# Attention plus top-2 MoE layer for 16 batches in raw Bass: a software-pipelined attention phase over rotating PSUM banks, then an expert phase that reuses the probability buffers

A Trainium2 kernel in raw Bass, reviewed for correctness before it was run.

## The reference

~~~python
import numpy as np
import jax
import jax.numpy as jnp
def _softmax(x, axis=-1):
    return jax.nn.softmax(x, axis=axis)
def _gelu(x):
    return jax.nn.gelu(x, approximate=True)
def _silu(x):
    return jax.nn.silu(x)
def _sigmoid(x):
    return jax.nn.sigmoid(x)
def _layernorm(x, axis=-1, eps=1e-05):
    m = jnp.mean(x, axis=axis, keepdims=True)
    v = jnp.var(x, axis=axis, keepdims=True)
    return (x - m) / jnp.sqrt(v + eps)
def _scatter_add(tgt, idx, src, axis=0):
    return tgt.at[idx].add(src)
def _segment_sum(src, seg, n):
    return jax.ops.segment_sum(src, seg, n)
kernel_name = 'mk_prb_d1_jaxref_r8_d171fb'
def setup_inputs(seed: int=0):
    np.random.seed(seed)
    _w = jnp.asarray
    def _L0_attn_setup():
        import jax, jax.numpy as jnp
        import numpy as np
        D_MODEL = 128
        N_HEADS = 16
        N_KV = 4
        HEAD_DIM = D_MODEL // N_HEADS
        SEQ = 256
        BATCH = 2
        CAP = 50.0
        EPS = 1e-05
        THETA = 10000.0
        def _rms_norm(x, eps=EPS):
            return x * jax.lax.rsqrt(jnp.mean(jnp.square(x), axis=-1, keepdims=True) + eps)
        def _rope_cos_sin(seq_len, head_dim, theta=THETA):
            inv_freq = 1.0 / theta ** (jnp.arange(0, head_dim, 2, dtype=jnp.float32) / head_dim)
            freqs = jnp.arange(seq_len, dtype=jnp.float32)[:, None] * inv_freq[None, :]
            return (jnp.cos(freqs)[None, :, None, :], jnp.sin(freqs)[None, :, None, :])
        def _apply_rope(x, cos, sin):
            d = x.shape[-1] // 2
            x1, x2 = (x[..., :d], x[..., d:])
            return jnp.concatenate([x1 * cos - x2 * sin, x2 * cos + x1 * sin], axis=-1).astype(x.dtype)
        key = jax.random.key(seed)
        ks = jax.random.split(key, 5)
        s = 0.02
        return {'x': jax.random.normal(ks[0], (BATCH, SEQ, D_MODEL), dtype=jnp.float32), 'w_q': jax.random.normal(ks[1], (D_MODEL, N_HEADS * HEAD_DIM), dtype=jnp.float32) * s, 'w_k': jax.random.normal(ks[2], (D_MODEL, N_KV * HEAD_DIM), dtype=jnp.float32) * s, 'w_v': jax.random.normal(ks[3], (D_MODEL, N_KV * HEAD_DIM), dtype=jnp.float32) * s, 'w_o': jax.random.normal(ks[4], (N_HEADS * HEAD_DIM, D_MODEL), dtype=jnp.float32) * s}
    _L0_attn_in = _L0_attn_setup()
    def _L0_ffn_setup():
        import jax, jax.numpy as jnp
        import numpy as np
        B, S, D, F, E = (2, 256, 128, 512, 8)
        LN_EPS = 1e-05
        def _layer_norm(x, gamma, beta):
            mu = jnp.mean(x, axis=-1, keepdims=True)
            var = jnp.mean(jnp.square(x - mu), axis=-1, keepdims=True)
            return (x - mu) * jax.lax.rsqrt(var + LN_EPS) * gamma + beta
        key = jax.random.key(seed)
        ks = jax.random.split(key, 8)
        def xavier(k, shape):
            fan_in, fan_out = (shape[-1], shape[-2])
            a = jnp.sqrt(6.0 / (fan_in + fan_out))
            return jax.random.uniform(k, shape, jnp.float32, -a, a)
        return {'tgt': jax.random.normal(ks[0], (B, S, D), jnp.float32), 'Wr': xavier(ks[1], (E, D)), 'br': jnp.zeros((E,), jnp.float32), 'W1': xavier(ks[2], (E, F, D)), 'b1': jnp.zeros((E, F), jnp.float32), 'W2': xavier(ks[3], (E, D, F)), 'b2': jnp.zeros((E, D), jnp.float32), 'gamma': jnp.ones((D,), jnp.float32), 'beta': jnp.zeros((D,), jnp.float32)}
    _L0_ffn_in = _L0_ffn_setup()
    _d = {'L0_attn_x': _L0_attn_in['x'], 'L0_attn_w_q': _L0_attn_in['w_q'], 'L0_attn_w_k': _L0_attn_in['w_k'], 'L0_attn_w_v': _L0_attn_in['w_v'], 'L0_attn_w_o': _L0_attn_in['w_o'], 'L0_ffn_Wr': _L0_ffn_in['Wr'], 'L0_ffn_br': _L0_ffn_in['br'], 'L0_ffn_W1': _L0_ffn_in['W1'], 'L0_ffn_b1': _L0_ffn_in['b1'], 'L0_ffn_W2': _L0_ffn_in['W2'], 'L0_ffn_b2': _L0_ffn_in['b2'], 'L0_ffn_gamma': _L0_ffn_in['gamma'], 'L0_ffn_beta': _L0_ffn_in['beta']}
    _x0 = _d['L0_attn_x']
    _d['L0_attn_x'] = jax.random.normal(jax.random.fold_in(jax.random.key(seed), 1), (16, 512, 128), dtype=_x0.dtype)
    del _x0
    return _d
def reference(L0_attn_x, L0_attn_w_q, L0_attn_w_k, L0_attn_w_v, L0_attn_w_o, L0_ffn_Wr, L0_ffn_br, L0_ffn_W1, L0_ffn_b1, L0_ffn_W2, L0_ffn_b2, L0_ffn_gamma, L0_ffn_beta):
    def _L0_attn_ref(x, w_q, w_k, w_v, w_o):
        import jax, jax.numpy as jnp
        import numpy as np
        D_MODEL = 128
        N_HEADS = 16
        N_KV = 4
        HEAD_DIM = D_MODEL // N_HEADS
        SEQ = 256
        BATCH = 2
        CAP = 50.0
        EPS = 1e-05
        THETA = 10000.0
        def _rms_norm(x, eps=EPS):
            return x * jax.lax.rsqrt(jnp.mean(jnp.square(x), axis=-1, keepdims=True) + eps)
        def _rope_cos_sin(seq_len, head_dim, theta=THETA):
            inv_freq = 1.0 / theta ** (jnp.arange(0, head_dim, 2, dtype=jnp.float32) / head_dim)
            freqs = jnp.arange(seq_len, dtype=jnp.float32)[:, None] * inv_freq[None, :]
            return (jnp.cos(freqs)[None, :, None, :], jnp.sin(freqs)[None, :, None, :])
        def _apply_rope(x, cos, sin):
            d = x.shape[-1] // 2
            x1, x2 = (x[..., :d], x[..., d:])
            return jnp.concatenate([x1 * cos - x2 * sin, x2 * cos + x1 * sin], axis=-1).astype(x.dtype)
        B, S, _ = x.shape
        q = (x @ w_q).reshape(B, S, N_HEADS, HEAD_DIM)
        k = (x @ w_k).reshape(B, S, N_KV, HEAD_DIM)
        v = (x @ w_v).reshape(B, S, N_KV, HEAD_DIM)
        q = _rms_norm(q)
        k = _rms_norm(k)
        cos, sin = _rope_cos_sin(S, HEAD_DIM)
        q = _apply_rope(q, cos, sin)
        k = _apply_rope(k, cos, sin)
        rep = N_HEADS // N_KV
        k = jnp.repeat(k, rep, axis=2)
        v = jnp.repeat(v, rep, axis=2)
        scores = jnp.einsum('bqhd,bkhd->bhqk', q, k) / np.sqrt(HEAD_DIM).astype(np.float32)
        scores = jnp.tanh(scores.astype(jnp.float32) / CAP) * CAP
        causal = jnp.tril(jnp.ones((S, S), dtype=bool))
        scores = jnp.where(causal[None, None], scores, -jnp.inf)
        probs = jax.nn.softmax(scores, axis=-1)
        y = jnp.einsum('bhqk,bkhd->bqhd', probs, v).reshape(B, S, N_HEADS * HEAD_DIM)
        return y @ w_o
    def _L0_ffn_ref(tgt, Wr, br, W1, b1, W2, b2, gamma, beta):
        import jax, jax.numpy as jnp
        import numpy as np
        B, S, D, F, E = (2, 256, 128, 512, 8)
        LN_EPS = 1e-05
        def _layer_norm(x, gamma, beta):
            mu = jnp.mean(x, axis=-1, keepdims=True)
            var = jnp.mean(jnp.square(x - mu), axis=-1, keepdims=True)
            return (x - mu) * jax.lax.rsqrt(var + LN_EPS) * gamma + beta
        logits = jnp.einsum('bsd,ed->bse', tgt, Wr) + br
        top_v, top_i = jax.lax.top_k(logits, 2)
        top_w = jax.nn.softmax(top_v, axis=-1)
        n_exp = logits.shape[-1]
        router_w = jnp.sum(jax.nn.one_hot(top_i, n_exp, dtype=top_w.dtype) * top_w[..., None], axis=-2)
        h = jnp.einsum('bsd,efd->bsef', tgt, W1) + b1
        h = jax.nn.relu(h)
        o = jnp.einsum('bsef,edf->bsed', h, W2) + b2
        tgt2 = jnp.einsum('bsed,bse->bsd', o, router_w)
        return _layer_norm(tgt + tgt2, gamma, beta)
    x = L0_attn_x
    xn = _layernorm(x, axis=-1)
    x = x + _L0_attn_ref(xn, L0_attn_w_q, L0_attn_w_k, L0_attn_w_v, L0_attn_w_o) + _L0_ffn_ref(xn, L0_ffn_Wr, L0_ffn_br, L0_ffn_W1, L0_ffn_b1, L0_ffn_W2, L0_ffn_b2, L0_ffn_gamma, L0_ffn_beta)
    return x
_drawn_inputs = setup_inputs
def setup_inputs(seed=0):
    import zlib
    import numpy as np
    out = dict(_drawn_inputs(seed))
    spreads = {'L0_ffn_br': (0.0, 0.1),
     'L0_ffn_b1': (0.0, 0.1),
     'L0_ffn_b2': (0.0, 0.1),
     'L0_ffn_gamma': (1.0, 0.2),
     'L0_ffn_beta': (0.0, 0.1)}
    factors = {'L0_attn_w_q': 8.0, 'L0_attn_w_k': 8.0, 'L0_attn_w_v': 8.0, 'L0_attn_w_o': 8.0}
    for name, (base, spread) in spreads.items():
        noise = np.random.default_rng([zlib.crc32(name.encode()), seed]).standard_normal(out[name].shape)
        drawn = base * np.exp(spread * noise) if base else spread * noise
        out[name] = jnp.asarray(drawn.astype(out[name].dtype))
    for name, factor in factors.items():
        out[name] = (out[name] * factor).astype(out[name].dtype)
    return out
~~~

## The kernel

A first version; none has passed the check yet.

The kernel computes x + attention(layernorm(x)) + moe_ffn(layernorm(x)) for 16 batches of 512 tokens, with x and the normalised x resident in SBUF. Attention is pipelined over batches: scores use an eight-term bf16 split of q and k, tanh and exp run on ScalarE, causal masks on GpSimd, and the transposes and projections of neighbouring batches share three PSUM banks numbered by a running index. When attention has drained, the probability buffers are reused for the expert weights and scratch. A second loop over batches then does routing, the eight experts, the final layer norm and the store.

~~~python
import numpy as np
import concourse.bass as bass
from concourse import mybir
from contextlib import ExitStack
BATCH, SEQ, D = 16, 512, 128
HEADS, KV, HD = 16, 4, 8
REP = HEADS // KV
E, F = 8, 512
P = 128
T = SEQ // P
FC = F // P
QK = (HEADS + KV) * HD
QKV = QK + KV * HD
CAP, EPS, THETA = 50.0, 1e-5, 10000.0
TERMS = 8
ROWS = TERMS * HD
SLOT = 1024
MASKS = 7
SLOTS = 5
def diag_slots():
    place = {}
    for pair in range(2):
        first, second = (0, 1) if pair == 0 else (3, 4)
        for a in range(2):
            h = 2 * pair + a
            place[h, 0] = first * SLOT + 512 * a
            place[h, 1] = second * SLOT + 512 * a
            place[h, 3] = second * SLOT + 512 * a + 384
            place[h, 2] = 2 * SLOT + 512 * pair + 256 * a
    return place
PLACE = diag_slots()
def build_program(nc, x, w_q, w_k, w_v, w_o, b1t, w1t, w2t, wrt, br, b2, gamma, beta, rope, out):
    f32 = mybir.dt.float32
    bf16 = mybir.dt.bfloat16
    ALU = mybir.AluOpType
    ACT = mybir.ActivationFunctionType
    X = mybir.AxisListType.X
    ctx = ExitStack()
    with ctx:
        def sb(name, shape, dt=f32):
            return ctx.enter_context(nc.sbuf_tensor(name, shape, dt))
        def sem(name):
            return ctx.enter_context(nc.semaphore(name))
        x_res = sb("x_res", [P, BATCH * T * D])
        xn_all = sb("xn_all", [P, BATCH * T * D])
        w_qkv = sb("w_qkv", [P, QKV])
        w_out = sb("w_out", [P, D])
        cos2 = sb("cos2", [P, T, HEADS + KV, HD])
        sin2 = sb("sin2", [P, T, HEADS + KV, HD])
        ident = sb("ident", [P, P])
        ident_b = sb("ident_b", [P, P], bf16)
        minus_half = sb("minus_half", [P, T * (HEADS + KV)])
        xn = sb("xn", [P, T, D])
        xnT = sb("xnT", [P, T * P])
        stats = sb("stats", [P, T, 6])
        mv = sb("mv", [P, T, 2])
        var_eps = sb("var_eps", [P, T])
        rstd = sb("rstd", [P, T])
        qk = sb("qk", [P, T, HEADS + KV, HD])
        qk_a = sb("qk_a", [P, T, HEADS + KV, HD])
        qk_b = sb("qk_b", [P, T, HEADS + KV, HD])
        ms = sb("ms", [P, T * (HEADS + KV)])
        rms = sb("rms", [P, T * (HEADS + KV)])
        part1 = sb("part1", [P, T, HEADS + KV, HD], bf16)
        part2 = sb("part2", [P, T, HEADS + KV, HD], bf16)
        part3 = sb("part3", [P, T, HEADS + KV, HD], bf16)
        q_rows = sb("q_rows", [P, T, HEADS, TERMS, HD], bf16)
        k_rows = sb("k_rows", [P, T, KV, 2, TERMS, HD], bf16)
        qT = [sb(f"qT{i}", [P, HEADS // 2, SEQ], bf16) for i in range(2)]
        kT = [sb(f"kT{i}", [P, KV, 2, SEQ], bf16) for i in range(2)]
        v_aug = [sb(f"v_aug{i}", [P, T, KV, 32]) for i in range(2)]
        probs = [sb(f"probs{i}", [P, SLOTS * SLOT]) for i in range(2)]
        y_raw = [sb(f"y_raw{i}", [P, SEQ]) for i in range(2)]
        den = [sb(f"den{i}", [P, T * REP]) for i in range(2)]
        y_tok = sb("y_tok", [P, T, HEADS * HD])
        yT = sb("yT", [P, T * P])
        w1_sb = sb("w1_sb", [P, E * F])
        w2_sb = probs[1][:, 1024:5120].rearrange("p (k d) -> p k d", d=D)
        b1_sb = sb("b1_sb", [P, E * FC])
        b2_sb = probs[0][:, 0:E * D].rearrange("p (e d) -> p e d", e=E)
        gb = probs[0][:, 1024:1280].rearrange("p (e d) -> p e d", e=2)
        wr_sb = sb("wr_sb", [P, E])
        br_sb = sb("br_sb", [P, E])
        iota_e = sb("iota_e", [P, E])
        lg = sb("lg", [P, T, E])
        m8 = sb("m8", [P, T, 8])
        i8 = sb("i8", [P, T, 8], mybir.dt.uint32)
        i8f = sb("i8f", [P, T, 2])
        d21 = sb("d21", [P, T])
        e21 = sb("e21", [P, T])
        w12 = sb("w12", [P, T, 2])
        oh = sb("oh", [P, 2, T, E])
        rw = sb("rw", [P, T, E])
        zero1 = sb("zero1", [P, 1])
        ob = probs[0][:, 1536:2048].rearrange("p (t d) -> p t d", t=T)
        u = probs[0][:, 2048:2560].rearrange("p (t d) -> p t d", t=T)
        fin = [probs[0][:, 2560:3072].rearrange("p (t d) -> p t d", t=T)]
        hT = [probs[1][:, 0:512], probs[1][:, 512:1024]]
        ps_score = [ctx.enter_context(nc.psum_tensor(f"ps_score{i}", [P, SLOT], f32)) for i in range(2)]
        ps_y = ctx.enter_context(nc.psum_tensor("ps_y", [P, SEQ], f32))
        ps_misc = [ctx.enter_context(nc.psum_tensor(f"ps_misc{i}", [P, 512], f32)) for i in range(3)]
        ps_h = [ps_score[i // 2][:, 512 * (i % 2):512 * (i % 2) + 512] for i in range(4)]
        fw_loaded = sem("fw_loaded")
        g_loaded = sem("g_loaded")
        x_loaded = [sem(f"x_loaded{i}") for i in range(2)]
        w_loaded = sem("w_loaded")
        consts_made = sem("consts_made")
        var_ready, rstd_ready = sem("var_ready"), sem("rstd_ready")
        xn_ready = sem("xn_ready")
        misc_full, misc_free = sem("misc_full"), sem("misc_free")
        qk_ready, sq_ready = sem("qk_ready"), sem("sq_ready")
        ms_ready, rms_ready = sem("ms_ready"), sem("rms_ready")
        qkn_ready, rope_ready, rope_step = sem("qkn_ready"), sem("rope_ready"), sem("rope_step")
        rows_ready, split_ready = sem("rows_ready"), sem("split_ready")
        score_full, score_free = sem("score_full"), sem("score_free")
        exp_done, mask_done = sem("exp_done"), sem("mask_done")
        pv_done, y_free = sem("pv_done"), sem("y_free")
        den_ready, dve_stat = sem("den_ready"), sem("dve_stat")
        kT_half = sem("kT_half")
        dve_tick, pool_tick = sem("dve_tick"), sem("pool_tick")
        xn_copied = sem("xn_copied")
        attn_done = sem("attn_done")
        f_xn, f_xT_full, f_xT_free, f_lg_full = sem("f_xn"), sem("f_xT_full"), sem("f_xT_free"), sem("f_lg_full")
        f_h_full, f_h_free, f_relu = sem("f_h_full"), sem("f_h_free"), sem("f_relu")
        f_o_full, f_o_free, f_chain = sem("f_o_full"), sem("f_o_free"), sem("f_chain")
        f_exp, f_top = sem("f_exp"), sem("f_top")
        f_varr, f_rstd, f_out, f_stored = sem("f_varr"), sem("f_rstd"), sem("f_out"), [sem(f"f_stored{i}") for i in range(2)]
        PRE = 9
        BODY = 15
        LACK = 4
        def misc_index(b, k):
            if b is None:
                return k
            return PRE - LACK + BODY * b + k if not isinstance(b, int) or b > 0 else PRE + k
        def misc_bank(b, k):
            return (misc_index(None, k) if b is None else misc_index(0, k) if isinstance(b, int) and b == 0
                    else PRE - LACK + k) % 3
        class Misc:
            def __init__(self, eng, b):
                self.eng, self.b, self.k = eng, b, 0
            def fill(self):
                n = misc_index(self.b, self.k)
                bank = ps_misc[misc_bank(self.b, self.k)]
                if not isinstance(n, int) or n >= 3:
                    self.eng.wait_ge(misc_free, n - 2)
                self.k += 1
                return bank
            def drain(self):
                bank = ps_misc[misc_bank(self.b, self.k)]
                self.eng.wait_ge(misc_full, misc_index(self.b, self.k) + 1)
                self.k += 1
                return bank
        block = ctx.enter_context(nc.Block())
        def batches(eng, body):
            body(0, 0)
            with eng.Fori(0, BATCH // 2 - 1) as i:
                body(i * 2 + 1, 1)
                body(i * 2 + 2, 0)
            body(BATCH - 1, 1)
        def is_first(b):
            return isinstance(b, int) and b == 0
        def is_last(b):
            return isinstance(b, int) and b == BATCH - 1
        @block.sync
        def _(sp):
            def load(b, par):
                sp.dma_start(x_res[:, bass.ds(b * (T * D), T * D)].rearrange("p (t d) -> p t d", t=T),
                             x[bass.ds(b, 1), :, :].rearrange("o (t p) d -> p (o t) d", p=P)).then_inc(x_loaded[par], 16)
            for b in range(2):
                load(b, b)
            with sp.Fori(1, BATCH // 2) as i:
                b = i * 2
                for par in range(2):
                    sp.wait_ge(x_loaded[par], b * 8)
                    load(b + par, par)
            sp.wait_ge(x_loaded[0], 16 * (BATCH // 2))
            sp.wait_ge(x_loaded[1], 16 * (BATCH // 2))
            with sp.Fori(0, BATCH) as b:
                sp.wait_ge(f_out, b + 1)
                sp.dma_start(out[bass.ds(b, 1), :, :].rearrange("o (t p) d -> p (o t) d", p=P),
                             fin[0][:, :, :]).then_inc(f_stored[0], 16)
            sp.wait_ge(f_stored[0], 16 * BATCH)
        @block.gpsimd
        def _(pool):
            nc.gpsimd.memset(ident[:, :], 0.0).then_inc(consts_made, 1)
            nc.gpsimd.memset(minus_half[:, :], -0.5).then_inc(consts_made, 1)
            for i in range(2):
                nc.gpsimd.memset(v_aug[i][:, :, :, :], 0.0).then_inc(consts_made, 1)
                nc.gpsimd.memset(kT[i][:, :, :, :], 0.0).then_inc(consts_made, 1)
            pool.wait_ge(consts_made, 6)
            for i in range(2):
                nc.gpsimd.memset(v_aug[i][:, :, :, HD:HD + 1], 1.0).then_inc(consts_made, 1)
            nc.gpsimd.affine_select(out=ident[:, :], in_=ident[:, :], compare_op=ALU.not_equal, fill=1.0, base=0,
                                    pattern=[[-1, P]], channel_multiplier=1).then_inc(consts_made, 1)
            pool.wait_ge(consts_made, 9)
            nc.gpsimd.tensor_copy(ident_b[:, :], ident[:, :]).then_inc(consts_made, 1)
            pool.dma_start(w_qkv[:, 0:HEADS * HD], w_q).then_inc(w_loaded, 16)
            pool.dma_start(w_qkv[:, HEADS * HD:QK], w_k).then_inc(w_loaded, 16)
            pool.dma_start(w_qkv[:, QK:QKV], w_v).then_inc(w_loaded, 16)
            pool.dma_start(w_out[:, :], w_o).then_inc(w_loaded, 16)
            pool.dma_start(cos2[:, :, :, :], rope[0].rearrange("(t p) h d -> p t h d", p=P)).then_inc(w_loaded, 16)
            pool.dma_start(sin2[:, :, :, :], rope[1].rearrange("(t p) h d -> p t h d", p=P)).then_inc(w_loaded, 16)
            pool.wait_ge(w_loaded, 96)
            def ln_rstd(b):
                pool.wait_ge(var_ready, b + 1)
                nc.gpsimd.tensor_tensor(rstd[:, :], var_eps[:, :], minus_half[:, 0:T], ALU.pow).then_inc(rstd_ready, 1)
            def copy_xn(b):
                pool.wait_ge(xn_ready, b * 4 + 4)
                nc.gpsimd.tensor_copy(xn_all[:, bass.ds(b * (T * D), T * D)],
                                      xn[:, :, :].rearrange("p t d -> p (t d)")).then_inc(xn_copied, 1)
            def square(b):
                pool.wait_ge(qk_ready, 4 * b + 4)
                nc.gpsimd.tensor_tensor(qk_a[:, :, :, :], qk[:, :, :, :], qk[:, :, :, :], ALU.mult).then_inc(sq_ready, 1)
            def rms_factor(b):
                pool.wait_ge(ms_ready, 2 * b + 2)
                nc.gpsimd.tensor_tensor(rms[:, :], ms[:, :], minus_half[:, :], ALU.pow).then_inc(rms_ready, 1)
            def rotate(b):
                pool.wait_ge(qkn_ready, b + 1)
                nc.gpsimd.tensor_tensor(qk_a[:, :, :, :], qk[:, :, :, :], cos2[:, :, :, :], ALU.mult).then_inc(rope_step, 1)
                for half in range(2):
                    o = HD // 2 * half
                    s = HD // 2 * (1 - half)
                    nc.gpsimd.tensor_tensor(
                        qk_b[:, :, :, o:o + 4].rearrange("p t h d -> p (t h) d"),
                        qk[:, :, :, s:s + 4].rearrange("p t h d -> p (t h) d"),
                        sin2[:, :, :, o:o + 4].rearrange("p t h d -> p (t h) d"), ALU.mult).then_inc(rope_step, 1)
                pool.wait_ge(rope_step, 3 * b + 3)
                nc.gpsimd.tensor_tensor(qk_a[:, :, :, :], qk_a[:, :, :, :], qk_b[:, :, :, :], ALU.add).then_inc(rope_ready, 1)
            def mask(b, g, par, unit):
                n = b * 4 + g
                pool.wait_ge(exp_done, n * 2 + (unit + 1))
                pool.sem_inc(pool_tick, 1)
                buf = probs[g % 2]
                slots = (0, 1) if unit == 0 else (2, 3, 4)
                for s in slots:
                    v = buf[:, s * SLOT:(s + 1) * SLOT]
                    if s == 2:
                        parts = [v.rearrange("p (a c) -> p a c", c=2 * P)[:, :, 0:P]]
                    elif s in (0, 3):
                        parts = [v.rearrange("p (a c) -> p a c", c=4 * P)[:, :, 0:P]]
                    else:
                        parts = [v.rearrange("p (a c) -> p a c", c=4 * P)[:, :, i * P:(i + 1) * P] for i in (0, 3)]
                    for part in parts:
                        nc.gpsimd.affine_select(out=part, in_=part, compare_op=ALU.is_ge, fill=0.0, base=0,
                                                pattern=[[0, part.shape[1]], [1, P]], channel_multiplier=-1)\
                            .then_inc(mask_done, 1)
            ln_rstd(0)
            copy_xn(0)
            square(0)
            rms_factor(0)
            rotate(0)
            def body(b, par):
                last = is_last(b)
                if not last:
                    ln_rstd(b + 1)
                    copy_xn(b + 1)
                for g in range(KV):
                    if g == 1 and not last:
                        square(b + 1)
                        rms_factor(b + 1)
                    mask(b, g, par, 0)
                    if g == 1 and not last:
                        rotate(b + 1)
                    mask(b, g, par, 1)
            batches(pool, body)
            pool.wait_ge(pv_done, BATCH * KV)
            nc.gpsimd.iota(iota_e[:, :], pattern=[[1, E]], base=0, channel_multiplier=0, allow_small_or_imprecise_dtypes=True).then_inc(consts_made, 1)
            pool.wait_ge(consts_made, 11)
            pool.dma_start(w1_sb[:, :], w1t).then_inc(fw_loaded, 16)
            pool.dma_start(w2_sb[:, :, :], w2t).then_inc(fw_loaded, 16)
            pool.dma_start(b1_sb[:, :], b1t).then_inc(fw_loaded, 16)
            pool.dma_start(wr_sb[:, :], wrt).then_inc(fw_loaded, 16)
            pool.dma_start(br_sb[:, :], br.rearrange("(o e) -> o e", o=1).broadcast_to([P, E])).then_inc(fw_loaded, 16)
            pool.dma_start(b2_sb[:, :, :], b2.rearrange("(o e) d -> o e d", o=1).broadcast_to([P, E, D])).then_inc(fw_loaded, 16)
            pool.dma_start(gb[:, 0, :], gamma.rearrange("(o e) -> o e", o=1).broadcast_to([P, D])).then_inc(g_loaded, 16)
            pool.dma_start(gb[:, 1, :], beta.rearrange("(o e) -> o e", o=1).broadcast_to([P, D])).then_inc(g_loaded, 16)
            with pool.Fori(0, BATCH) as b:
                pool.wait_ge(f_varr, b + 1)
                nc.gpsimd.tensor_tensor(rstd[:, :], var_eps[:, :], minus_half[:, 0:T], ALU.pow).then_inc(f_rstd, 1)
        @block.scalar
        def _(act):
            def tanh(b, g, k):
                n = b * 4 + g
                act.wait_ge(score_full, n * SLOTS + (k + 1))
                if k == 0 and not (is_first(b) and g < 2):
                    act.wait_ge(pv_done, n - 1)
                nc.scalar.activation(probs[g % 2][:, k * SLOT:(k + 1) * SLOT], ps_score[(SLOTS * g + k) % 2][:, :],
                                     ACT.Tanh, scale=1.0 / (CAP * HD ** 0.5)).then_inc(score_free, 1)
            def exp(b, g, k0, k1):
                act.wait_ge(score_free, (b * 4 + g) * SLOTS + k1)
                v = probs[g % 2][:, k0 * SLOT:k1 * SLOT]
                nc.scalar.activation(v, v, ACT.Exp, scale=CAP).then_inc(exp_done, 1)
            def body(b, par):
                for g in range(KV):
                    tanh(b, g, 0)
                    tanh(b, g, 1)
                    exp(b, g, 0, 2)
                    tanh(b, g, 2)
                    tanh(b, g, 3)
                    tanh(b, g, 4)
                    exp(b, g, 2, SLOTS)
            batches(act, body)
            with act.Fori(0, BATCH) as b:
                act.wait_ge(f_top, b + 1)
                nc.scalar.activation(e21[:, :], d21[:, :], ACT.Exp).then_inc(f_exp, 1)
                for e in range(E):
                    for c in range(FC):
                        k = e * FC + c
                        act.wait_ge(f_h_full, b * (E * FC) + (k + 1))
                        if k >= 2:
                            act.wait_ge(f_h_free, b * (E * FC) + (k - 1))
                        nc.scalar.activation(hT[k % 2][:, :], ps_h[k % 4], ACT.Relu,
                                             bias=b1_sb[:, k:k + 1]).then_inc(f_relu, 1)
        @block.tensor
        def _(pe):
            pe.wait_ge(consts_made, 10)
            def scores(b, g, par, k):
                j = (b * 4 + g) * SLOTS + k
                if not (is_first(b) and SLOTS * g + k < 2):
                    pe.wait_ge(score_free, j - 1)
                dst = ps_score[(SLOTS * g + k) % 2]
                for (h, i), at in sorted(PLACE.items(), key=lambda it: it[1]):
                    if at // SLOT != k:
                        continue
                    head = REP * g + h
                    at -= k * SLOT
                    n = SEQ - P * i
                    last = nc.tensor.matmul(dst[:, at:at + n], kT[par][:, g, head % 2, i * P:(i + 1) * P],
                                            qT[par][:, head // 2, i * P:SEQ], start=(at % 512 == 0), stop=True,
                                            skip_group_check=True)
                last.then_inc(score_full, 1)
            def pv(b, g, par):
                n = b * 4 + g
                pe.wait_ge(mask_done, n * MASKS + MASKS)
                if not (is_first(b) and g == 0):
                    pe.wait_ge(y_free, n)
                for i in range(T):
                    for h in range(REP):
                        at = PLACE[h, i]
                        last = nc.tensor.matmul(ps_y[32 * h:32 * h + 32, i * P:SEQ], v_aug[par][:, i, g, :],
                                                probs[g % 2][:, at:at + SEQ - P * i], start=(i == 0), stop=(i == T - 1),
                                                skip_group_check=True)
                last.then_inc(pv_done, 1)
            def y_transpose(misc, b, g):
                pe.wait_ge(y_free, b * 4 + (g + 1))
                bank = misc.fill()
                for t in range(T):
                    last = nc.tensor.transpose(bank[:, t * P:(t + 1) * P], y_raw[g % 2][:, t * P:(t + 1) * P], ident[:, :])
                last.then_inc(misc_full, 1)
            def y_tok_transpose(misc, k_n):
                pe.wait_ge(misc_free, misc_index(*k_n) + 1)
                bank = misc.fill()
                for t in range(T):
                    last = nc.tensor.transpose(bank[:, t * P:(t + 1) * P], y_tok[:, t, :], ident[:, :])
                last.then_inc(misc_full, 1)
            def out_proj(misc, b, k_yT):
                pe.wait_ge(misc_free, misc_index(*k_yT) + 1)
                bank = misc.fill()
                for t in range(T):
                    last = nc.tensor.matmul(bank[:, t * P:(t + 1) * P], yT[:, t * P:(t + 1) * P], w_out[:, :],
                                            start=(t == 0), stop=True, skip_group_check=True)
                last.then_inc(misc_full, 1)
            def xn_transpose(misc, b):
                pe.wait_ge(xn_ready, b * 4 + 4)
                bank = misc.fill()
                for t in range(T):
                    last = nc.tensor.transpose(bank[:, t * P:(t + 1) * P], xn[:, t, :], ident[:, :])
                last.then_inc(misc_full, 1)
            def qkv(misc, k_xT):
                pe.wait_ge(misc_free, misc_index(*k_xT) + 1)
                for half in range(2):
                    bank = misc.fill()
                    for u in range(2):
                        t = 2 * half + u
                        last = nc.tensor.matmul(bank[:, u * QKV:(u + 1) * QKV], xnT[:, t * P:(t + 1) * P], w_qkv[:, :],
                                                start=(u == 0), stop=True, skip_group_check=True)
                    last.then_inc(misc_full, 1)
            def k_transpose(misc, b, which):
                pe.wait_ge(rows_ready, b * 9 + 9)
                bank = misc.fill()[:, :].bitcast(bf16)
                for u in range(2):
                    for t in range(T):
                        at = (u * T + t) * P
                        last = nc.tensor.transpose(bank[:, at:at + P],
                                                   k_rows[:, t, 2 * which + u, :, :, :].rearrange("p v r d -> p (v r d)"),
                                                   ident_b[:, :])
                last.then_inc(misc_full, 1)
            def q_transpose(misc, b, t):
                bank = misc.fill()[:, :].bitcast(bf16)
                for j in range(HEADS // 2):
                    last = nc.tensor.transpose(bank[:, j * P:(j + 1) * P],
                                               q_rows[:, t, 2 * j:2 * j + 2, :, :].rearrange("p h r d -> p (h r d)"),
                                               ident_b[:, :])
                last.then_inc(misc_full, 1)
            misc = Misc(pe, None)
            pe.wait_ge(w_loaded, 96)
            xn_transpose(misc, 0)
            qkv(misc, (None, 0))
            for which in range(2):
                k_transpose(misc, 0, which)
            for t in range(T):
                q_transpose(misc, 0, t)
            def body(b, par):
                misc = Misc(pe, b)
                first, last = is_first(b), is_last(b)
                for g in range(KV):
                    if g == 0:
                        pe.wait_ge(misc_free, misc_index(b, 0))
                    scores(b, g, par, 0)
                    scores(b, g, par, 1)
                    if g == 0:
                        if not first:
                            y_transpose(misc, b - 1, 2)
                        if not last:
                            k_x = (b, misc.k)
                            xn_transpose(misc, b + 1)
                    if g == 1 and not first:
                        k_n = (b, misc.k)
                        y_transpose(misc, b - 1, 3)
                    if g == 2:
                        if not first:
                            k_y = (b, misc.k)
                            y_tok_transpose(misc, k_n)
                        y_transpose(misc, b, 0)
                    if g == 3:
                        if not first:
                            out_proj(misc, b - 1, k_y)
                        y_transpose(misc, b, 1)
                        if not last:
                            for t in range(1, T):
                                q_transpose(misc, b + 1, t)
                    scores(b, g, par, 2)
                    scores(b, g, par, 3)
                    if g > 0:
                        pv(b, g - 1, par)
                    elif not first:
                        pv(b - 1, KV - 1, 1 - par)
                    scores(b, g, par, 4)
                    if not last:
                        if g == 0:
                            qkv(misc, k_x)
                        if g == 2:
                            k_transpose(misc, b + 1, 0)
                            k_transpose(misc, b + 1, 1)
                            q_transpose(misc, b + 1, 0)
                return misc
            batches(pe, body)
            b = BATCH - 1
            misc = Misc(pe, b)
            misc.k = BODY - PRE
            pv(b, KV - 1, 1)
            y_transpose(misc, b, 2)
            k_n = (b, misc.k)
            y_transpose(misc, b, 3)
            k_y = (b, misc.k)
            y_tok_transpose(misc, k_n)
            out_proj(misc, b, k_y)
            pe.wait_ge(attn_done, 1)
            pe.wait_ge(fw_loaded, 96)
            with pe.Fori(0, BATCH) as b:
                pe.wait_ge(f_xn, b + 1)
                for t in range(T):
                    last = nc.tensor.transpose(ps_misc[0][:, t * P:(t + 1) * P], xn[:, t, :], ident[:, :])
                last.then_inc(f_xT_full, 1)
                pe.wait_ge(f_xT_free, b + 1)
                for t in range(T):
                    last = nc.tensor.matmul(ps_misc[1][:, t * E:(t + 1) * E], xnT[:, t * P:(t + 1) * P], wr_sb[:, :],
                                            start=(t == 0), stop=True, skip_group_check=True)
                last.then_inc(f_lg_full, 1)
                def second(k):
                    e, c = k // FC, k % FC
                    pe.wait_ge(f_relu, b * (E * FC) + (k + 1))
                    if c == 0:
                        pe.wait_ge(f_o_free, b * E + e)
                    for t in range(T):
                        last = nc.tensor.matmul(ps_y[:, t * P:(t + 1) * P], hT[k % 2][:, t * P:(t + 1) * P],
                                                w2_sb[:, e * FC + c, :], start=(t == 0 and c == 0), stop=(c == FC - 1),
                                                skip_group_check=True)
                    last.then_inc(f_h_free, 1)
                for k in range(E * FC):
                    nc.tensor.matmul(ps_h[k % 4], w1_sb[:, k * P:(k + 1) * P], xnT[:, :], start=True, stop=True).then_inc(f_h_full, 1)
                    if k >= 1:
                        second(k - 1)
                second(E * FC - 1)
        @block.vector
        def _(dve):
            dve.wait_ge(consts_made, 10)
            def copy_out(bank, dst):
                return nc.vector.tensor_copy(dst, bank).then_inc(misc_free, 1)
            def layer_norm(b, par):
                dve.wait_ge(x_loaded[par], b * 8 + (16 if par == 0 else 8))
                for t in range(T):
                    nc.vector.bn_stats(stats[:, t, :], x_res[:, bass.ds(b * (T * D) + t * D, D)]).then_inc(dve_stat, 1)
                dve.wait_ge(dve_stat, b * 8 + 4)
                dve.sem_inc(dve_tick, 1)
                for t in range(T):
                    nc.vector.bn_aggr(mv[:, t, :], stats[:, t, :]).then_inc(dve_stat, 1)
                dve.wait_ge(dve_stat, b * 8 + 8)
                nc.vector.tensor_scalar(var_eps[:, :], mv[:, :, 1], EPS, None, ALU.add).then_inc(var_ready, 1)
                dve.wait_ge(rstd_ready, b + 1)
                if not is_first(b):
                    dve.wait_ge(xn_copied, b)
                for t in range(T):
                    nc.vector.tensor_scalar(xn[:, t, :], x_res[:, bass.ds(b * (T * D) + t * D, D)],
                                            mv[:, t, 0:1], rstd[:, t:t + 1], ALU.subtract, ALU.mult).then_inc(xn_ready, 1)
            def drain_xT(misc):
                copy_out(misc.drain()[:, :], xnT[:, :])
            def drain_qkv(misc, b, par):
                for half in range(2):
                    bank = misc.drain()[:, 0:2 * QKV].rearrange("p (u c) -> p u c", u=2)
                    nc.vector.tensor_copy(
                        qk[:, 2 * half:2 * half + 2, :, :].rearrange("p u h d -> p u (h d)"), bank[:, :, 0:QK]).then_inc(qk_ready, 1)
                    for u in range(2):
                        done = nc.vector.tensor_copy(
                            v_aug[par][:, 2 * half + u, :, 0:HD],
                            bank[:, u, QK:QKV].rearrange("p (g d) -> p g d", g=KV))
                        if u == 0:
                            done.then_inc(qk_ready, 1)
                    done.then_inc(misc_free, 1)
            def rms_norm(b):
                dve.wait_ge(sq_ready, b + 1)
                nc.vector.tensor_reduce(ms[:, :], qk_a[:, :, :, :].rearrange("p t h d -> p (t h) d"), X, ALU.add).then_inc(ms_ready, 1)
                dve.wait_ge(ms_ready, 2 * b + 1)
                nc.vector.tensor_scalar(ms[:, :], ms[:, :], 1.0 / HD, EPS, ALU.mult, ALU.add).then_inc(ms_ready, 1)
            def rms_scale(b):
                dve.wait_ge(rms_ready, b + 1)
                v = qk[:, :, :, :].rearrange("p t h d -> p (t h) d")
                nc.vector.tensor_tensor(v, v, rms[:, :].unsqueeze(2).broadcast_to([P, T * (HEADS + KV), HD]), ALU.mult).then_inc(qkn_ready, 1)
            def split(b):
                dve.wait_ge(rope_ready, b + 1)
                nc.vector.tensor_copy(part1[:, :, :, :], qk_a[:, :, :, :]).then_inc(split_ready, 1)
                dve.wait_ge(split_ready, 4 * b + 1)
                nc.vector.tensor_tensor(qk_b[:, :, :, :], qk_a[:, :, :, :], part1[:, :, :, :], ALU.subtract).then_inc(split_ready, 1)
                dve.wait_ge(split_ready, 4 * b + 2)
                nc.vector.tensor_copy(part2[:, :, :, :], qk_b[:, :, :, :]).then_inc(split_ready, 1)
                dve.wait_ge(split_ready, 4 * b + 3)
                nc.vector.tensor_tensor(part3[:, :, :, :], qk_b[:, :, :, :], part2[:, :, :, :], ALU.subtract).then_inc(split_ready, 1)
                dve.wait_ge(split_ready, 4 * b + 4)
                for n, part in enumerate((part1, part2, part3)):
                    c = len(range(n, TERMS, 3))
                    for var in range(2):
                        nc.vector.tensor_copy(
                            k_rows[:, :, :, var, n:TERMS:3, :],
                            part[:, :, HEADS:HEADS + KV, :].unsqueeze(3).broadcast_to([P, T, KV, c, HD])).then_inc(rows_ready, 1)
                    c = min(3, TERMS - 3 * n)
                    nc.vector.tensor_copy(
                        q_rows[:, :, :, 3 * n:3 * n + c, :],
                        part[:, :, 0:HEADS, :].unsqueeze(3).broadcast_to([P, T, HEADS, c, HD])).then_inc(rows_ready, 1)
            def drain_k(misc, par, which):
                bank = misc.drain()[:, :].bitcast(bf16).rearrange("p (u c) -> p u c", u=2)
                nc.vector.tensor_copy(kT[par][0:ROWS, 2 * which:2 * which + 2, 0, :], bank[0:ROWS]).then_inc(kT_half, 1)
                nc.vector.tensor_copy(kT[par][ROWS:P, 2 * which:2 * which + 2, 1, :], bank[ROWS:P]).then_inc(misc_free, 1)
            def drain_q(misc, par, t):
                bank = misc.drain()[:, :].bitcast(bf16).rearrange("p (j c) -> p j c", c=P)
                copy_out(bank, qT[par][:, :, t * P:(t + 1) * P])
            def take_y(b, g):
                dve.wait_ge(pv_done, b * 4 + (g + 1))
                nc.vector.tensor_copy(y_raw[g % 2][:, :], ps_y[:, :]).then_inc(y_free, 1)
            def normalise(misc, b, g):
                n = b * 4 + g
                bank = misc.drain()[:, :].rearrange("p (th c) -> p th c", c=32)
                nc.vector.reciprocal(den[g % 2][:, :], bank[:, :, HD]).then_inc(den_ready, 1)
                dve.wait_ge(den_ready, n + 1)
                nc.vector.tensor_tensor(
                    y_tok[:, :, g * REP * HD:(g + 1) * REP * HD].rearrange("p t (h d) -> p t h d", d=HD),
                    bank[:, :, 0:HD].rearrange("p (t h) d -> p t h d", t=T),
                    den[g % 2][:, :].rearrange("p (t h) -> p t h", t=T).unsqueeze(3).broadcast_to([P, T, REP, HD]),
                    ALU.mult).then_inc(misc_free, 1)
            def add_out(misc, b):
                bank = misc.drain()
                v = x_res[:, bass.ds(b * (T * D), T * D)]
                nc.vector.tensor_tensor(v, v, bank[:, :], ALU.add).then_inc(misc_free, 1)
            misc = Misc(dve, None)
            layer_norm(0, 0)
            drain_xT(misc)
            drain_qkv(misc, 0, 0)
            rms_norm(0)
            rms_scale(0)
            split(0)
            drain_k(misc, 0, 0)
            drain_k(misc, 0, 1)
            for t in range(T):
                drain_q(misc, 0, t)
            def body(b, par):
                misc = Misc(dve, b)
                first, last = is_first(b), is_last(b)
                if not first:
                    normalise(misc, b - 1, 2)
                if not last:
                    layer_norm(b + 1, 1 - par)
                    drain_xT(misc)
                if not first:
                    take_y(b - 1, 3)
                if not last:
                    drain_qkv(misc, b + 1, 1 - par)
                if not first:
                    normalise(misc, b - 1, 3)
                if not last:
                    rms_norm(b + 1)
                    rms_scale(b + 1)
                take_y(b, 0)
                if not last:
                    split(b + 1)
                if not first:
                    copy_out(misc.drain()[:, :], yT[:, :])
                normalise(misc, b, 0)
                take_y(b, 1)
                if not last:
                    drain_k(misc, 1 - par, 0)
                    drain_k(misc, 1 - par, 1)
                    drain_q(misc, 1 - par, 0)
                if not first:
                    add_out(misc, b - 1)
                normalise(misc, b, 1)
                if not last:
                    for t in range(1, T):
                        drain_q(misc, 1 - par, t)
                take_y(b, 2)
            batches(dve, body)
            b = BATCH - 1
            misc = Misc(dve, b)
            misc.k = BODY - PRE
            take_y(b, 3)
            normalise(misc, b, 2)
            normalise(misc, b, 3)
            copy_out(misc.drain()[:, :], yT[:, :])
            add_out(misc, b)
            dve.wait_ge(misc_free, PRE + BODY * BATCH)
            dve.wait_ge(fw_loaded, 96)
            dve.wait_ge(g_loaded, 32)
            nc.vector.memset(zero1[:, :], 0.0).then_inc(attn_done, 1)
            dve.wait_ge(attn_done, 1)
            chain = [0]
            with dve.Fori(0, BATCH) as b:
                chain[0] = 0
                N_CHAIN = 64
                def link(ins):
                    chain[0] += 1
                    ins.then_inc(f_chain, 1)
                    dve.wait_ge(f_chain, b * N_CHAIN + chain[0])
                    dve.sem_inc(dve_tick, 1)
                xb = xn_all[:, bass.ds(b * (T * D), T * D)]
                nc.vector.tensor_copy(xn[:, :, :].rearrange("p t d -> p (t d)"), xb).then_inc(f_xn, 1)
                dve.wait_ge(f_xT_full, b + 1)
                nc.vector.tensor_copy(xnT[:, :], ps_misc[0][:, :]).then_inc(f_xT_free, 1)
                dve.wait_ge(f_lg_full, b + 1)
                link(nc.vector.tensor_tensor(lg[:, :, :], ps_misc[1][:, 0:T * E].rearrange("p (t e) -> p t e", e=E),
                                             br_sb[:, :].unsqueeze(1).broadcast_to([P, T, E]), ALU.add))
                for t in range(T):
                    link(nc.vector.max(m8[:, t, :], lg[:, t, :]))
                for t in range(T):
                    link(nc.vector.max_index(i8[:, t, :], m8[:, t, :], lg[:, t, :]))
                link(nc.vector.tensor_copy(i8f[:, :, :], i8[:, :, 0:2]))
                nc.vector.tensor_tensor(d21[:, :], m8[:, :, 1], m8[:, :, 0], ALU.subtract).then_inc(f_top, 1)
                dve.wait_ge(f_exp, b + 1)
                link(nc.vector.tensor_scalar(w12[:, :, 0], e21[:, :], 1.0, None, ALU.add))
                link(nc.vector.reciprocal(w12[:, :, 0], w12[:, :, 0]))
                link(nc.vector.tensor_tensor(w12[:, :, 1], e21[:, :], w12[:, :, 0], ALU.mult))
                for j in range(2):
                    link(nc.vector.tensor_tensor(oh[:, j, :, :], iota_e[:, :].unsqueeze(1).broadcast_to([P, T, E]),
                                                 i8f[:, :, j:j + 1].broadcast_to([P, T, E]), ALU.is_equal))
                    link(nc.vector.tensor_tensor(oh[:, j, :, :], oh[:, j, :, :],
                                                 w12[:, :, j:j + 1].broadcast_to([P, T, E]), ALU.mult))
                link(nc.vector.tensor_tensor(rw[:, :, :], oh[:, 0, :, :], oh[:, 1, :, :], ALU.add))
                for e in range(E):
                    dve.wait_ge(f_h_free, b * (E * FC) + (e + 1) * FC)
                    nc.vector.tensor_tensor(ob[:, :, :], ps_y[:, :].rearrange("p (t d) -> p t d", t=T),
                                            b2_sb[:, e, :].unsqueeze(1).broadcast_to([P, T, D]), ALU.add).then_inc(f_o_free, 1)
                    dve.wait_ge(f_o_free, b * E + (e + 1))
                    for t in range(T):
                        ins = nc.vector.scalar_tensor_tensor(u[:, t, :], ob[:, t, :], rw[:, t, e:e + 1],
                                                             xn[:, t, :] if e == 0 else u[:, t, :], ALU.mult, ALU.add)
                        if t < T - 1:
                            ins.then_inc(f_chain, 1)
                            chain[0] += 1
                        else:
                            link(ins)
                for t in range(T):
                    link(nc.vector.bn_stats(stats[:, t, :], u[:, t, :]))
                for t in range(T):
                    link(nc.vector.bn_aggr(mv[:, t, :], stats[:, t, :]))
                nc.vector.tensor_scalar(var_eps[:, :], mv[:, :, 1], EPS, None, ALU.add).then_inc(f_varr, 1)
                dve.wait_ge(f_rstd, b + 1)
                for t in range(T):
                    link(nc.vector.tensor_scalar(u[:, t, :], u[:, t, :], mv[:, t, 0:1], rstd[:, t:t + 1], ALU.subtract, ALU.mult))
                link(nc.vector.tensor_tensor(u[:, :, :], u[:, :, :], gb[:, 0, :].unsqueeze(1).broadcast_to([P, T, D]), ALU.mult))
                link(nc.vector.tensor_tensor(u[:, :, :], u[:, :, :], gb[:, 1, :].unsqueeze(1).broadcast_to([P, T, D]), ALU.add))
                dve.wait_ge(f_stored[0], b * 16)
                nc.vector.tensor_tensor(fin[0][:, :, :].rearrange("p t d -> p (t d)"), u[:, :, :].rearrange("p t d -> p (t d)"), x_res[:, bass.ds(b * (T * D), T * D)], ALU.add).then_inc(f_out, 1)
                assert chain[0] == N_CHAIN, chain[0]
def kernel(**inputs):
    import concourse.bacc as bacc
    from concourse.bass_utils import run_bass_kernel_spmd
    nc = bacc.Bacc("TRN2", target_bir_lowering=False, num_devices=1)
    get = {n: np.asarray(a) for n, a in inputs.items()}
    inv_freq = (1.0 / THETA ** (np.arange(0, HD, 2, dtype=np.float32) / np.float32(HD))).astype(np.float32)
    angle = np.arange(SEQ, dtype=np.float32)[:, None] * inv_freq[None, :]
    cos, sin = np.cos(angle), np.sin(angle)
    rope = np.stack([np.concatenate([cos, cos], 1), np.concatenate([-sin, sin], 1)])
    rope = np.broadcast_to(rope[:, :, None, :], (2, SEQ, HEADS + KV, HD))
    laid = {
        "x": get["L0_attn_x"],
        "w_q": get["L0_attn_w_q"], "w_k": get["L0_attn_w_k"], "w_v": get["L0_attn_w_v"], "w_o": get["L0_attn_w_o"],
        "b1t": get["L0_ffn_b1"].reshape(E * FC, P).T,
        "w1t": get["L0_ffn_W1"].transpose(2, 0, 1).reshape(D, E * F),
        "w2t": get["L0_ffn_W2"].transpose(0, 2, 1).reshape(E * FC, P, D).transpose(1, 0, 2),
        "wrt": get["L0_ffn_Wr"].T,
        "br": get["L0_ffn_br"], "b2": get["L0_ffn_b2"], "gamma": get["L0_ffn_gamma"], "beta": get["L0_ffn_beta"],
        "rope": rope.astype(np.float32),
    }
    laid = {n: np.ascontiguousarray(a) for n, a in laid.items()}
    args = {n: nc.dram_tensor(f"in_{n}", a.shape, mybir.dt.from_np(a.dtype), kind="ExternalInput").ap() for n, a in laid.items()}
    out = nc.dram_tensor("out_0", (BATCH, SEQ, D), mybir.dt.float32, kind="ExternalOutput").ap()
    build_program(nc, out=out, **args)
    r = run_bass_kernel_spmd(nc, [{f"in_{n}": a for n, a in laid.items()}], core_ids=[0])
    return r.results[0]["out_0"]
~~~

## The check

The check is the build for the chip, then a run in the instruction-level simulator with its race detector on. The run must end, and the outputs must be finite and agree with the reference within bounds. The ways it can end:

A. it passes
B. a data race: two accesses to the same memory (SBUF, PSUM or DRAM) that nothing orders, a PSUM bank conflict among them
C. a semaphore race: a wait that different increments can meet, or an increment or clear that is not ordered with a wait and can change what the wait sees
D. deadlock or hang: instructions wait on each other for ever, whether the build finds the cycle, the simulator stops, or the run times out
E. NaN or inf turns up in an output or on the way
F. wrong values: finite, but they differ from the reference by more than the check allows
G. a read of memory that was never written or still holds another tile's data, or an access out of bounds
H. the build refuses the kernel: no space, an operand or instruction that the hardware rules do not allow, or a check of the builder such as low-precision accumulation
I. the chip stops the program with an error

## The review, before the run

**Misc banks, the running index.** PE fills `ps_misc`, DVE drains it, and `misc_full`/`misc_free` order the two.
- The prologue makes 9 fills: xn 1, qkv 2, k 2, q 4.
- Body 0 makes 11, since it lacks two y transposes, `y_tok` and `out_proj`.
- Bodies 1 to 14 make 15 each, 210 in all.
- Body 15 makes 6 and the tail makes 4.

The sum is 9 + 11 + 210 + 6 + 4 = 240. The other count agrees: each batch needs 9 fills for its q/k/v and 6 for its output, and 15 × 16 = 240. `misc_index(15, 9)` = 5 + 225 + 9 = 239, so the last drain brings the count to 240.

Each drain adds exactly one to `misc_free`. `copy_out`, `normalise` and `add_out` add one each. `drain_k` adds one on its second copy, because the first goes to `kT_half`. `drain_qkv` adds one per half. Nothing else increments it. The fill order on PE matches the drain order on DVE in the first, middle and last bodies.

**The hand-over to the expert phase.** After the tail's `add_out`, DVE runs `dve.wait_ge(misc_free, PRE + BODY * BATCH)`. That is 9 + 240 = 249, and the semaphore stops at 240. The prologue's 9 are already inside BODY × BATCH, because the last body skips exactly those 9 fills.

DVE therefore never reaches the memset that increments `attn_done`. PE stays at `pe.wait_ge(attn_done, 1)`, ACT at `f_top`, GpSimd at `f_varr` and SP at `f_out`. No later instruction can supply the missing nine. This line deserves the least trust; `BODY * BATCH` would be the reachable value.

**What could fail earlier, in the attention phase:**
- `ps_score`: PE waits for `score_free` at j-1, so the tanh two slots back has finished. Slot parity holds because a batch has 20 slots.
- `probs`: tanh waits `pv_done` at n-1, exp waits its tanhs, masks wait `exp_done`, and pv waits 7 masks per group (3 + 4). Safe.
- `ps_y` and `y_raw`: pv waits `y_free` at n. Each `take_y` comes after the `normalise` that proves the older transpose was read. Safe.
- `xn`, `xnT`, `qk_a`, `qk_b`, `k_rows`, `q_rows`, `v_aug`, `kT`, `qT`: each reuse is ordered through `xn_copied`, `misc_full`, `qk_ready`, `qkn_ready`, `rope_ready` or `pv_done`.
- `x_loaded`: one DMA in flight per semaphore. The DVE values 8b+16 (even) and 8b+8 (odd) are right.
- Written bits: `start=(at % 512 == 0)` hits the first matmul of each bank. In pv, `start=(i == 0)` covers all 512 columns of each quadrant. The Trainium skill's page "PSUM — Partial Sum Buffer" says later matmuls overwrite where bits are clear, so this works.
- Engine cycles: following the bodies in order on all engines shows no circular wait before the tail.

**Space.** SBUF comes to about 205,300 bytes per partition. The skill's "SBUF — State Buffer" page gives about 208 KiB usable, so it fits. PSUM uses 4 + 1 + 3 = 8 banks.

**Expert phase, if it were reached.** The loads into `probs` follow `pv_done` ≥ 64. The chain count is 18 + 32 + 14 = 64 and matches `N_CHAIN`. `ps_h`, `hT`, `ps_y` and `fin` are each guarded across trips.

**Numerics.** The eight split terms, rope signs, mask direction, top-2 weights and layer norms match the reference. Normalised scores stay below about 2.9, so exp is safe.

**Remaining doubt.** The build could object to an operand form, such as the 32-column output at partition 96 or a four-level broadcast copy. The race detector could object to a same-engine reuse. Either would come before the hang.

Chances: A 2%, B 4%, C 2%, D 86%, E 1%, F 1%, G 1%, H 2%, I 1%.

Forecast: D

## The result

The version deadlocked.

~~~text
DeadlockException: Deadlock detected!
simulate(): machine quiescent with 7 timeline(s) still parked — deadlock:
  core 0 I-2317: parked on SemWait { wait: SyncWait { sync_type: semaphore, id: 132, ant_name: Some("attn_done"), wait_mode: sem_ge_imm, wait_value: Some(1), wait_reg: None }, receive_overhead_ns: 12 }
  core 0 I-3202: parked on SemWait { wait: SyncWait { sync_type: semaphore, id: 110, ant_name: Some("misc_free"), wait_mode: sem_ge_imm, wait_value: Some(249), wait_reg: None }, receive_overhead_ns: 11 }
  core 0 I-3540: parked on SemWait { wait: SyncWait { sync_type: semaphore, id: 147, ant_name: Some("f_out"), wait_mode: sem_ge_reg, wait_value: None, wait_reg: Some("SP_tmp_98") }, receive_overhead_ns: 0 }
  core 0 I-3568: parked on DeviceAcquire { device: Engine { engine: Activation, component: WAIT_STAGE }, role: OTHER, parts: DeviceParts { mask: 65535, mode: 0 } }
  core 0 I-498: parked on SemWait { wait: SyncWait { sync_type: semaphore, id: 145, ant_name: Some("f_varr"), wait_mode: sem_ge_reg, wait_value: None, wait_reg: Some("Pool_tmp_495") }, receive_overhead_ns: 35 }
  core 0 I-499: parked on DeviceAcquire { device: Engine { engine: Pool, component: WAIT_STAGE }, role: OTHER, parts: DeviceParts { mask: 65535, mode: 0 } }
  core 0 I-878: parked on SemWait { wait: SyncWait { sync_type: semaphore, id: 144, ant_name: Some("f_top"), wait_mode: sem_ge_reg, wait_value: None, wait_reg: Some("Activation_tmp_875") }, receive_overhead_ns: 8 }
  The program has branches, so an instruction said to be still to come may never run.
  Core 0: DVE is stuck at I-3202 (EventSemaphore, just before kernel.py:631): misc_free (Sem110) is 240 and must be >= 249. Everything found on this core that adds to it has run; DVE I-3199 (TensorTensor, kernel.py:572) is the last in program order.
  Core 0: PL is stuck at I-498 (TensorTensor, kernel.py:279): f_varr (Sem145) is 0 and must be >= 1. DVE I-3480 (TensorScalarPtr, kernel.py:682) would add 1, but comes 159 instructions after I-3202, where DVE is stuck.
  Core 0: SP is stuck at I-3540 (FusedRegOps, just before kernel.py:180): f_out (Sem147) is 0 and must be >= 1. DVE I-3515 (TensorTensor, kernel.py:689) would add 1, but comes 180 instructions after I-3202, where DVE is stuck.
  Core 0: ACT is stuck at I-878 (Activation, kernel.py:305): f_top (Sem144) is 0 and must be >= 1. DVE I-3274 (TensorTensor, kernel.py:654) would add 1, but comes 38 instructions after I-3202, where DVE is stuck.
[cut]
~~~

## The repair

A later version passed the same check. Against the failing version:

~~~diff
--- before.py
+++ after.py
@@ -625,7 +625,7 @@
             normalise(misc, b, 3)
             copy_out(misc.drain()[:, :], yT[:, :])
             add_out(misc, b)
-            dve.wait_ge(misc_free, PRE + BODY * BATCH)
+            dve.wait_ge(misc_free, BODY * BATCH)
             dve.wait_ge(fw_loaded, 96)
             dve.wait_ge(g_loaded, 32)
             nc.vector.memset(zero1[:, :], 0.0).then_inc(attn_done, 1)
~~~

## Why

The fault is the last wait of the attention phase, on VectorE: `dve.wait_ge(misc_free, PRE + BODY * BATCH)`. With `PRE = 9`, `BODY = 15` and `BATCH = 16` it asks for 249. The semaphore can only reach 240.

`misc_free` counts drains of the three `ps_misc` banks, one increment per drain:

- The prologue drains 9 banks for batch 0: one for xn, two for qkv, two for k, four for q.
- Body 0 drains 11, because it skips the four that belong to a previous batch. That is what `LACK = 4` records.
- Bodies 1 to 14 drain 15 each, which makes 210.
- Body 15 drains 6, because it prepares no next batch, and the tail drains 4.

The sum is 240. The index formula agrees: the tail starts at `misc.k = BODY - PRE`, so its fourth drain is number 5 + 225 + 9 = 239 counting from zero. The prologue's 9 are batch 0's share of `BODY * BATCH`, and the wait adds them a second time.

The tool shows the same numbers: "misc_free (Sem110) is 240 and must be >= 249. Everything found on this core that adds to it has run". VectorE is stuck at I-3202, "just before kernel.py:631". By the diff's line numbers, line 631 is `nc.vector.memset(zero1[:, :], 0.0).then_inc(attn_done, 1)`.

In VectorE's code order the wait stands before that memset, the only instruction that raises `attn_done`. It also stands before the whole expert loop. TensorE meets `pe.wait_ge(attn_done, 1)` after its own attention tail, so it waits for VectorE. I-2317 in the list is parked on that semaphore. GpSimd waits for `f_varr`, ScalarE for `f_top` and SP for `f_out`. The tool finds the instructions that would raise these three 159, 38 and 180 instructions after I-3202. VectorE itself waits for nobody: nothing is left that could raise `misc_free`. This is an unreachable count with four engines queued behind it, not a cycle.

The repair changes one line, to `dve.wait_ge(misc_free, BODY * BATCH)`. It cures the fault and does not hide it. The count reaches 240 only when all 240 drains have finished, the last being batch 15's `add_out` into `x_res`. So the wait still holds back `attn_done`, and with it TensorE's reuse of `ps_misc[0]` and `ps_misc[1]`, until every bank has been read. It also keeps the later reads of `x_res` behind the last `add_out`.

The three lines after it (`fw_loaded`, `g_loaded` and the memset) are unchanged and have nothing to do with the fault. The same goes for `LACK`, `misc_index` and the bodies, whose counts were already consistent.

The later version passed with this as its only difference, so nothing else in the expert phase stood in the way. The failing run does not show that by itself, since VectorE never entered that phase. The printed message is cut, but the part shown already names the root.

## On a chip

The fault would hang a chip too: the Trainium skill's page "Debugging Trainium Hangs" lists unsatisfiable semaphore waits among the usual causes of a kernel hang, and an execute that outlives its timeout returns `NRT_TIMEOUT` or status 1204. That nothing could raise `misc_free` past 240 rests on the code and the simulator's message; no chip run is shown.

## The review in hindsight

The review was right in both letter and cause. The deciding step was to add up the increments over the prologue, the first, middle and last bodies and the tail, "9 + 11 + 210 + 6 + 4 = 240", and to set the sum beside the wait's 249. It then cross-checked the sum with `misc_index(15, 9)`, and it confirmed that each drain adds exactly one, noting that the first copy of `drain_k` goes to `kT_half`.

It also named where TensorE, ScalarE, GpSimd and SP would stop, and the tool's list matches. The value it called reachable, `BODY * BATCH`, is the one the repair uses. The run gives no ground to fault its account. Its remaining doubts, a build refusal or a race report ahead of the hang, did not come about.

## What to carry to other kernels

In a software pipeline with a prologue, peeled first and last trips and a tail, add up every increment of a running semaphore and compare the total with the final wait. A prologue that does the first trip's share early, where the last trip skips that share as here, is already inside trips × per-trip count, so adding it again makes the wait unreachable. When a tool says that everything that adds to a semaphore has run, look for a wrong count at that wait or a missing increment, and check whether the other parked engines wait for instructions that come after it.
